# A change to a kernel

A Trainium2 kernel in raw Bass. Each change is traced through the code before it is run; then its result is given, and at the end why.

## The inputs

From the reference program:

~~~python
kernel_name = 'mk_seq_postln_d2_jaxref_r8_9cd775'
~~~

The reference program's inputs, by name, type and shape:

~~~text
L0_attn_x: float32 [1, 2048, 128]
L0_attn_Q_w: float32 [16, 128, 64]
L0_attn_Q_b: float32 [16, 64]
L0_attn_K_w: float32 [16, 128, 64]
L0_attn_K_b: float32 [16, 64]
L0_attn_V_w: float32 [16, 128, 64]
L0_attn_V_b: float32 [16, 64]
L0_attn_O_w: float32 [16, 64, 128]
L0_attn_O_b: float32 [128]
L0_ffn_w1_w: float32 [512, 128]
L0_ffn_w1_s: float32 [512]
L0_ffn_w2_w: float32 [512, 128]
L0_ffn_w2_s: float32 [512]
L0_ffn_h1_w: float32 [512, 512]
L0_ffn_h1_s: float32 [512]
L0_ffn_h2_w: float32 [512, 512]
L0_ffn_h2_s: float32 [512]
L0_ffn_w3_w: float32 [128, 512]
L0_ffn_w3_s: float32 [128]
L1_attn_wq: float32 [128, 128]
L1_attn_bq: float32 [128]
L1_attn_wk: float32 [128, 128]
L1_attn_bk: float32 [128]
L1_attn_wv: float32 [128, 128]
L1_attn_bv: float32 [128]
L1_attn_wo: float32 [128, 128]
L1_attn_bo: float32 [128]
L1_attn_wfq: float32 [128, 128]
L1_attn_bfq: float32 [128]
L1_attn_wfg: float32 [128, 128]
L1_attn_bfg: float32 [128]
L1_attn_up: float32 [16, 1, 8]
L1_attn_uz: float32 [16, 1, 8]
L1_ffn_W: float32 [128, 128]
L1_ffn_b: float32 [128]
L1_ffn_lora_down: float32 [4, 100]
L1_ffn_lora_up: float32 [50, 4]
L1_ffn_down_aux: float32 [100, 128]
L1_ffn_up_aux: float32 [128, 50]
~~~

## The kernel

This version passes the check below. Parts that the changes do not touch are left out, as marked.

~~~python
import math
from contextlib import ExitStack
import numpy as np
import concourse.bass as bass
from concourse import mybir
F32 = mybir.dt.float32
F16 = mybir.dt.float16
BF16 = mybir.dt.bfloat16
ALU = mybir.AluOpType
ACT = mybir.ActivationFunctionType
AX = mybir.AxisListType
P = 128
S = 2048
DM = 128
NT = S // P
QC = 512
NQ = S // QC
H0, D0 = 16, 64
H1, D1 = 16, 8
HID = 512
RP = 4
NEG = -1e30
EPS = 1e-5
HEADROOM = 20.0
assert DM == P and 2 * D0 == P and H1 * D1 == DM
def build(nc, a, out):
    x_dram = a["L0_attn_x"].rearrange("b s d -> (b s) d")
    out_dram = out.rearrange("b s d -> (b s) d")
    persist = ExitStack()
    x_sb = persist.enter_context(nc.sbuf_tensor("x_sb", [P, NT, DM], F32))
    xt = persist.enter_context(nc.sbuf_tensor("xt", [P, S], F32))
    yt = persist.enter_context(nc.sbuf_tensor("yt", [P, S], F32))
    ident = persist.enter_context(nc.sbuf_tensor("ident", [P, P], F32))
    NH = HID // P
    LAYERS = (("w1", NH, 1), ("w2", NH, 1), ("h1", NH, NH), ("h2", NH, NH), ("w3", 1, NH))
    mid = ExitStack()
    wt = {n: mid.enter_context(nc.sbuf_tensor(f"wt_{n}", [P, i, o * P], F32)) for n, o, i in LAYERS}
    sc = {n: mid.enter_context(nc.sbuf_tensor(f"sc_{n}", [P, o], F32)) for n, o, i in LAYERS}
    with ExitStack() as ctx:
        def sb(name, shape, dt=F32):
            return ctx.enter_context(nc.sbuf_tensor(name, shape, dt))
        def psum(name, shape, dt=F32):
            return ctx.enter_context(nc.psum_tensor(name, shape, dt))
        def sem(name):
            return ctx.enter_context(nc.semaphore(name))
        NPAIR = H0 // 2
        NU = NPAIR * NQ
        RING = 6
        LEAD = 20
        EARLY = 8
        wq = sb("wq", [P, 2, D0])
        wk = sb("wk", [P, 2, D0])
        w_part = {n: [sb(f"w{n}_{part}", [P, H0 - 2, D0], F16) for part in ("hi", "lo")] for n in "kq"}
# ... lines 54 to 61 left out
        hi = {n: sb(f"{n}_hi", [P, 2, S], F16) for n in "qk"}
        lo = {n: sb(f"{n}_lo", [P, 2, S], F16) for n in "qk"}
# ... lines 64 to 83 left out
        ps_y = psum("ps_y", [P, QC])
        s_ldx = [sem(f"s_ldx{g}") for g in range(4)]
        s_ldw = {n: sem(f"s_ld_{n}") for n in ("k", "q", "v", "o")}
        s_ld0 = {n: sem(f"s_ld0_{n}") for n in ("k", "q", "v")}
        s_ldf = sem("s_ldf")
        s_cst = sem("s_cst")
        s_xt = sem("s_xt")
        s_xtc = [sem(f"s_xtc{g}") for g in range(4)]
        s_wst = sem("s_wst")
        s_hx = sem("s_hx")
        s_hw = sem("s_hw")
        s_xs = sem("s_xs")
        s_ws = sem("s_ws")
        s_pj = sem("s_pj")
        s_pjh = sem("s_pjh")
        s_pjl = sem("s_pjl")
        s_pjv = sem("s_pjv")
        s_ob = sem("s_ob")
        s_xp = sem("s_xp")
        s_xf = sem("s_xf")
        s_yp = sem("s_yp")
        s_yf = sem("s_yf")
# ... lines 106 to 118 left out
        TURNS = [(u, kt) for u in range(NU) for kt in range(4 * (u % NQ) + 4)]
        TP = len(TURNS) // NPAIR
        FIRST = [TURNS.index((u, 0)) for u in range(NU)] + [len(TURNS)]
        ADDED, n_add = [], 0
        for _, kt in TURNS:
            n_add += kt > 0
            ADDED.append(n_add + (kt == 0))
        def diag(qc, kt):
            return kt - 4 * qc if kt >= 4 * qc else None
# ... lines 128 to 131 left out
        def off(qc, kt):
            j = diag(qc, kt)
            return 0 if j is None or kt < 2 else P * j
        FGROUPS = [(n, o) for n, no, ni in LAYERS for o in (range(no) if ni > 1 else (None,))]
        BLOCKS = [(u, t, c) for u in range(NU) for t in range(4) for c in range(u % NQ + 1)]
        BEND = [sum(4 * (w % NQ + 1) for w in range(u + 1)) for u in range(NU)]
        def width(b):
            u, t, c = BLOCKS[b]
            return P * (t + 1) if c == u % NQ else QC
# ... lines 141 to 186 left out
        SCALED = {}
        BEFORE, PLAN, AFTER = plan()
        AT = {op[:2]: op[2] for op in BEFORE + [op for _, ys in PLAN for op in ys] + AFTER}
        w_stage = {n: raw["h1"][:, 2 * i:2 * i + 2, :].rearrange("p o n -> p (o n)")[:, 0:(H0 - 2) * D0] for i, n in enumerate("kq")}
        def x_bank(g):
            return ps_x[:, g, :] if g < 2 else ps_y[:, :] if g == 2 else ps_o[:, :]
        block = ctx.enter_context(nc.Block())
        @block.sync
        def _(sp):
            def load_x(g):
                sp.dma_start(x_sb[:, 4 * g:4 * g + 4, :],
                             x_dram.rearrange("(t p) d -> p t d", p=P)[:, 4 * g:4 * g + 4, :]).then_inc(s_ldx[g], 16)
# ... lines 199 to 221 left out
            def place_max(u):
                sp.wait_ge(s_yf, AT["mt", u] + 1)
                if u >= 4:
                    sp.wait_ge(s_st, FIRST[u - 3])
                for part in range(2):
                    sp.dma_start(mrow[part:part + 97:32, u % 4, :].rearrange("r (t q) -> r t q", q=P),
                                 maxrow[:, u % 2, part, :]).then_inc(s_mrd[u % 4], 16)
            def place_scale(u):
                sp.wait_ge(s_yf, AT["sum", u] + 1)
                if u >= 2:
                    sp.wait_ge(s_cx, u - 1)
                for t in range(4):
                    sp.dma_start(rbc[:, u % 2, t * P:(t + 1) * P],
                                 rden[32 * t:32 * t + 32, :].rearrange("a (b n) -> a b n", b=1).to_broadcast([32, 4, P]))\
                        .then_inc(s_rb[u % 2], 16)
# ... lines 237 to 242 left out
        def _(pool):
# ... lines 244 to 258 left out
            for g in range(4):
                pool.wait_ge(s_xtc[g], 1)
                if g == 0:
                    pool.wait_ge(s_xt, 4)
                pool.tensor_copy(x_part[:, g, 0, :], xt[:, g * QC:(g + 1) * QC]).then_inc(s_hx, 1)
                pool.wait_ge(s_hx, g + 1)
                pool.tensor_tensor(x_part[:, g, 1, :], xt[:, g * QC:(g + 1) * QC], x_part[:, g, 0, :], ALU.subtract).then_inc(s_xs, 1)
            pool.wait_ge(s_wst, 32)
            for i, n in enumerate("kq"):
                hi_w, lo_w = [part[:, :, :].rearrange("p h d -> p (h d)") for part in w_part[n]]
                pool.tensor_copy(hi_w, w_stage[n]).then_inc(s_hw, 1)
                pool.wait_ge(s_hw, i + 1)
                pool.tensor_tensor(lo_w, w_stage[n], hi_w, ALU.subtract).then_inc(s_ws, 1)
            def scale(u):
                pool.wait_ge(s_oc, u + 1)
                pool.wait_ge(s_rb[u % 2], 64 * (u // 2 + 1))
                if u >= 2:
                    pool.wait_ge(s_yp, AT["yo", u - 2] + 1)
                pool.tensor_tensor(ctxn[:, u % 2, :], pv_raw[:, u % 2, :], rbc[:, u % 2, :], ALU.mult).then_inc(s_cx, 1)
# ... lines 278 to 295 left out
        def _(act):
# ... lines 297 to 299 left out
            for g in (1, 3):
                act.wait_ge(s_xt, g + 1)
                act.activation(xt[:, g * QC:(g + 1) * QC], x_bank(g), ACT.Copy).then_inc(s_xtc[g], 1)
            act.wait_ge(s_ld0["k"], 32)
            act.wait_ge(s_ld0["q"], 32)
# ... lines 305 to 313 left out
            def exps(turn):
                u, kt = TURNS[turn]
                o = off(u % NQ, kt)
                act.wait_ge(s_st, turn + 1)
                if MASKED[turn]:
                    act.wait_ge(s_mk, MASKED[turn])
                if turn >= RING:
                    act.wait_ge(s_pv, turn - RING + 1)
                    act.wait_ge(s_ad, ADDED[turn - RING])
                act.activation(probs[:, turn % RING, :, o:], ps_e[:, turn % 2, :, o:], ACT.Exp, scale=1.0 / math.sqrt(D0))\
                    .then_inc(s_ex, 1)
            def copy_pv(u):
                act.wait_ge(s_pv, FIRST[u + 1])
                if u >= 2:
                    act.wait_ge(s_cx, u - 1)
                act.activation(pv_raw[:, u % 2], ps_o[:, :], ACT.Copy).then_inc(s_oc, 1)
            def empty(op):
                kind, i, n = op
# ... lines 332 to 339 left out
                elif kind == "v":
                    p, g = divmod(i, 4)
                    act.wait_ge(s_yp, n + 1)
                    if p >= 2:
                        act.wait_ge(s_pv, TP * (p - 1))
                    act.activation(v[:, p % 2, 4 * g:4 * g + 4, :].rearrange("p t d -> p (t d)"), ps_y[:, :], ACT.Copy)\
                        .then_inc(s_yf, 1)
                elif kind == "wt":
                    name, o = FGROUPS[i]
                    out = wt[name][:, 0, :] if o is None else wt[name][:, :, o * P:(o + 1) * P]
                    act.wait_ge(s_yp, n + 1)
                    act.activation(out, ps_y[:, :] if o is None else ps_y[:, :].rearrange("p (i q) -> p i q", q=P), ACT.Copy)\
                        .then_inc(s_yf, 1)
            for turn, (u, kt) in enumerate(TURNS):
                exps(turn)
                if turn == 8:
                    act.wait_ge(s_ws, 2)
                    act.dma_start(raw["h1"][:, :, :], a["L0_ffn_h1_w"].rearrange("(t p) i -> p t i", p=P)).then_inc(s_ldf, 16)
                if kt == 1 and u > 0:
                    copy_pv(u - 1)
                for op in PLAN[turn][1]:
                    empty(op)
            copy_pv(NU - 1)
        @block.tensor
        def _(pe):
# ... lines 365 to 380 left out
            def values(out, p, g):
                if g == 0 and p < 2:
                    pe.wait_ge((s_ld0, s_ldw)[p]["v"], 16)
                for t in range(4):
                    mm = pe.matmul(out[:, t * P:(t + 1) * P], xt[:, (4 * g + t) * P:(4 * g + t + 1) * P],
                                   wv[:, 2 * p:2 * p + 2, :].rearrange("m h d -> m (h d)"), start=True, stop=True)
                return mm
            def max_products(b):
# ... lines 389 to 393 left out
                if p > 0 and b == BEND[u - 1] and qc == 0:
                    pe.wait_ge(s_yf, AT["qk", 8 * p + 7] + 1)
                for h in range(2):
                    rows = slice(D0 * h, D0 * h + D0)
# ... lines 398 to 400 left out
            def use_y(op):
                kind, i, n = op
                if n:
                    pe.wait_ge(s_yf, n)
                else:
                    pe.wait_ge(s_xtc[2], 1)
# ... lines 407 to 426 left out
                else:
                    pe.wait_ge(s_cx, i + 1)
                    last = pe.matmul(ps_y[:, :], wo[:, i // NQ, :], ctxn[:, i % 2, :], start=True, stop=True)
                last.then_inc(s_yp, 1)
            def scores(turn, xs):
                u, kt = TURNS[turn]
# ... lines 433 to 457 left out
            def maxima(turn, first):
                u, kt = TURNS[turn]
                o = off(u % NQ, kt)
                for h in range(2):
                    row = 64 * h + 32 * first
                    mm = pe.matmul(ps_e[:, turn % 2, h, o:], negone[row:row + 2, :], mrow[row:row + 2, u % 4, o:],
                                   start=first == 1, stop=first == 0)
                return mm
            def pv(turn):
# ... lines 467 to 470 left out
                if kt == 0:
# ... lines 472 to 475 left out
                    if p > 0 and qc == 0:
                        pe.wait_ge(s_yf, AT["v", 4 * p + 3] + 1)
                for h in range(2):
                    mm = pe.matmul(ps_o[D0 * h:D0 * h + D0, o:], v[:, p % 2, kt, D0 * h:D0 * h + D0],
# ... lines 480 to 483 left out
            def x_features(g):
                pe.wait_ge(s_ldx[g], 16)
                for t in range(4):
                    tr = pe.transpose(x_bank(g)[:, t * P:(t + 1) * P], x_sb[:, 4 * g + t, :], ident[:, :])
                tr.then_inc(s_xt, 1)
            def first_proj(i):
                if i % 2 == 0:
                    pe.wait_ge(s_xtc[i // 2], 1)
                if i >= 4:
                    pe.wait_ge(s_pjl, i - 3)
                proj(ps_e[:, i % 4 // 2, i % 2], 0, i).then_inc(s_pj, 1)
            def first_values(g):
                pe.wait_ge(s_pjl, 5 + g)
                values(ps_e[:, g // 2, g % 2], 0, g).then_inc(s_pj, 1)
            def out_bias():
                pe.wait_ge(s_ldw["o"], 48)
                pe.wait_ge(s_xtc[3], 1)
                for p in range(NPAIR):
                    mm = pe.matmul(ps_o[:, 0:1], wo[:, p, :], bv[:, p:p + 1], start=p == 0, stop=p == NPAIR - 1)
                mm.then_inc(s_ob, 1)
# ... lines 504 to 542 left out
        def _(dve):
            for g in (0, 2):
                dve.wait_ge(s_xt, g + 1)
                dve.tensor_copy(xt[:, g * QC:(g + 1) * QC], x_bank(g)).then_inc(s_xtc[g], 1)
            dve.wait_ge(s_cst, 3)
            dve.wait_ge(s_ld0["k"], 32)
            dve.wait_ge(s_ld0["q"], 32)
            def first_low(i):
                n, c = "kq"[i % 2], i // 2
                cols = slice(c * QC, (c + 1) * QC)
                dve.wait_ge(s_pjh, i + 1)
                dve.scalar_tensor_tensor(lo[n][:, 0, cols], ps_e[:, i % 4 // 2, i % 2], (bk if n == "k" else bq)[:, 0:1],
                                         hi[n][:, 0, cols], ALU.add, ALU.subtract).then_inc(s_pjl, 1)
            def take_max(n, b):
                u, t, c = BLOCKS[b]
# ... lines 558 to 569 left out
            def split_max(u):
                dve.wait_ge(s_xf, BEND[u])
                if u >= 1:
                    dve.wait_ge(s_yp, AT["mt", u - 1] + 1)
                for r in range(2):
                    ins = dve.reduce_max(rowmax[:, :, r, :], maxpart[:, u % 2, :, :, 0:u % NQ + 1], AX.X)
                ins.then_inc(s_rm, 1)
            def empty(op):
                kind, i, n = op
                if kind == "mt":
                    dve.wait_ge(s_yp, n + 1)
                    if i >= 2:
                        dve.wait_ge(s_mrd[(i - 2) % 4], 32 * ((i - 2) // 4 + 1))
                    dve.tensor_copy(maxrow[:, i % 2, 0, :], ps_y[0:16, 0:P]).then_inc(s_mh, 1)
                    dve.wait_ge(s_mh, i + 1)
                    dve.tensor_tensor(maxrow[:, i % 2, 1, :], ps_y[0:16, 0:P], maxrow[:, i % 2, 0, :], ALU.subtract)\
                        .then_inc(s_yf, 1)
                elif kind == "qk":
                    (p, i), c = divmod(i, 8), i % 8 // 2
                    name = "kq"[i % 2]
                    cols = slice(c * QC, (c + 1) * QC)
                    dve.wait_ge(s_hi, 8 * (p - 1) + i + 1)
                    dve.scalar_tensor_tensor(lo[name][:, p % 2, cols], ps_y[:, :], (bk if name == "k" else bq)[:, p:p + 1],
                                             hi[name][:, p % 2, cols], ALU.add, ALU.subtract).then_inc(s_yf, 1)
                elif kind == "sum":
                    dve.wait_ge(s_yp, n + 1)
                    if i >= 1:
                        dve.wait_ge(s_rb[(i - 1) % 2], 64 * ((i - 1) // 2 + 1))
                    dve.reciprocal(rden[:, :], ps_y[:, 0:P]).then_inc(s_yf, 1)
                elif kind == "yo":
                    cols = slice(i % NQ * QC, (i % NQ + 1) * QC)
                    dve.wait_ge(s_yp, n + 1)
                    if i >= NQ:
                        dve.wait_ge(s_yf, AT["yo", i - NQ] + 1)
                    else:
                        dve.wait_ge(s_yi, 1)
                    dve.tensor_tensor(yt[:, cols], yt[:, cols], ps_y[:, :], ALU.add).then_inc(s_yf, 1)
            dve.wait_ge(s_cst, 10)
            first_low(0)
# ... lines 609 to 618 left out
            def first_sums():
                dve.wait_ge(s_ob, 1)
                dve.tensor_tensor(obias[:, :], ps_o[:, 0:1], bo[:, :], ALU.add).then_inc(s_ob, 1)
                dve.wait_ge(s_ob, 2)
                for g in range(4):
                    dve.wait_ge(s_xtc[g], 1)
                dve.tensor_scalar(yt[:, :], xt[:, :], obias[:, 0:1], None, ALU.add).then_inc(s_yi, 1)
            def mask_scores(turn):
                u, kt = TURNS[turn]
                if MASKED[turn]:
                    j, o = diag(u % NQ, kt), off(u % NQ, kt)
                    w = P * (j + 1) - o
                    dve.wait_ge(s_st, turn + 1)
                    x = ps_e[:, turn % 2, :, o:o + w]
                    tri = ahead[:, 2 * P - w:].rearrange("p (a n) -> p a n", a=1).to_broadcast([P, 2, w])
                    dve.tensor_tensor(x, x, tri, ALU.add).then_inc(s_mk, 1)
# ... lines 635 to 647 left out
            for op in AFTER:
                empty(op)
            dve.wait_ge(s_yf, len(AT))
    NC = 4
    KB = S // NC
    HG = 4
    NG = H1 // HG
    HALF = S // 2
    Q_PART, K_PART = (0, 0, 0, 1, 1, 2), (0, 1, 2, 0, 1, 0)
    R_A = len(Q_PART) * D1
    R_W1, R_W0, R_M, R_END = R_A + 6, R_A + 9, R_A + 12, R_A + 14
    assert R_END <= 64
    NJ = 8
    JB = S // NJ
    qd = nc.dram_tensor("q_rows", (H1, R_A, S), BF16, kind="Internal").ap()
    kd = nc.dram_tensor("k_rows", (H1, R_A, S), BF16, kind="Internal").ap()
    ga = nc.dram_tensor("a_rows", (R_W1 - R_A, H1, S), BF16, kind="Internal").ap()
    gd = nc.dram_tensor("w_rows", (R_M - R_W1, NC, H1, S), BF16, kind="Internal").ap()
    l1 = ExitStack()
    v1 = l1.enter_context(nc.sbuf_tensor("v1", [P, NT, H1, D1 + 1], F32))
    krows = l1.enter_context(nc.sbuf_tensor("krows", [P, 2, HG, HALF], BF16))
    qrows = l1.enter_context(nc.sbuf_tensor("qrows", [P, 3, 2, HG, QC], BF16))
    s_q = [l1.enter_context(nc.semaphore(f"s_q{b}")) for b in range(3)]
    s_k = [l1.enter_context(nc.semaphore(f"s_k{b}")) for b in range(2)]
    RANK, DD = a["L1_ffn_lora_down"].shape
    UD = a["L1_ffn_lora_up"].shape[0]
    x1t = yt[:, :].rearrange("p (t d) -> p t d", d=DM)
    end_w = {n: l1.enter_context(nc.sbuf_tensor(f"end_{n}", list(shape), F32)) for n, shape in
             (("wo", (P, DM)), ("bo", (P, DM)), ("b", (P, DM)), ("w", (P, DM)), ("ua", (P, UD)), ("lu", (UD, RANK)),
              ("ld", (RANK, DD)), ("da", (DD, DM)))}
    s_ew = l1.enter_context(nc.semaphore("s_ew"))
    def load_k_chunk(eng, g, c):
        j, at = divmod(c * QC, HALF)
        eng.dma_start(krows[64 * j:64 * j + R_A, g % 2, :, at:at + QC],
                      kd[HG * g:HG * g + HG, :, c * QC:(c + 1) * QC].rearrange("h r s -> r h s")).then_inc(s_k[g % 2], 16)
    def load_k(eng, g):
        for c in range(NQ):
            load_k_chunk(eng, g, c)
    def load_q(eng, u):
        g, qc = divmod(u, NQ)
        for j in range(2):
            for c in range(2):
                eng.dma_start(qrows[64 * j:64 * j + R_A, u % 3, c, :, :],
                              qd[HG * g:HG * g + HG, :, qc * QC:(qc + 1) * QC].rearrange("h r s -> r h s"))\
                    .then_inc(s_q[u % 3], 16)
    def load_g(eng, u):
        g, qc = divmod(u, NQ)
        for j in range(2):
            for c in range(2):
                eng.dma_start(qrows[64 * j + R_A:64 * j + R_W1, u % 3, c, :, :],
                              ga[:, HG * g:HG * g + HG, qc * QC:(qc + 1) * QC]).then_inc(s_q[u % 3], 16)
                eng.dma_start(qrows[64 * j + R_W1:64 * j + R_M, u % 3, c, :, :],
                              gd[:, 2 * j + c, HG * g:HG * g + HG, qc * QC:(qc + 1) * QC]).then_inc(s_q[u % 3], 16)
    with ExitStack() as ctx:
        def sb(name, shape, dt=F32):
            return ctx.enter_context(nc.sbuf_tensor(name, shape, dt))
        def psum(name, shape, dt=F32):
            return ctx.enter_context(nc.psum_tensor(name, shape, dt))
        def sem(name):
            return ctx.enter_context(nc.semaphore(name))
        gate = sb("gate", [P, 2, QC])
        act_a = sb("act_a", [P, NH, QC])
        act_b = x_sb[:, :, :].rearrange("p (i t) d -> p i (t d)", i=NH)
        act_c = sb("act_c", [P, NH, QC])
        stats = sb("stats", [P, 4, 6])
        mv = sb("mv", [P, 4, 2])
        veps = sb("veps", [P, 4])
        root = sb("root", [P, 4])
        rstd = sb("rstd", [P, 4])
        t1 = sb("t1", [P, 4])
        xn = sb("xn", [P, 4, P])
        w1 = {n: sb(f"l1_{n}", [P, DM]) for n in ("wq", "wk", "wv", "wfq", "wfg")}
        col = {n: sb(f"l1_{n}", [P, 1]) for n in ("bq", "bk", "bfq", "bfg", "up", "uz")}
        bv = sb("l1_bv", [P, DM])
        mq = sb("mq", [P, 2, QC])
        mk = sb("mk", [P, 2, QC])
        qs = sb("qs", [P, 2, QC])
        rest = sb("rest", [P, QC])
        parts = {n: sb(f"parts_{n}", [P, 2, 3, QC], BF16) for n in "qk"}
        cgate = sb("cgate", [P, S])
        blk = sb("blk", [P, H1])
# ... lines 729 to 744 left out
        ps_g = [psum(f"ps_g{n}", [P, QC]) for n in range(2)]
        ps_u = [psum(f"ps_u{n}", [P, QC]) for n in range(2)]
        ps_h = [psum(f"ps_h{n}", [P, QC]) for n in range(2)]
        ps_t = psum("ps_t", [P, QC])
        ps_j = psum("ps_j", [P, QC])
        s_w = sem("s_w")
        s_i = sem("s_i")
        s_cr = sem("s_cr")
        s_dv = sem("s_dv")
        s_bl = sem("s_bl")
        s_fb = sem("s_fb")
        s_tp = sem("s_tp")
        s_tf = sem("s_tf")
        s_ve = sem("s_ve")
        s_rt = sem("s_rt")
        s_g = sem("s_g")
        s_ga = sem("s_ga")
        s_u = sem("s_u")
        s_gu = sem("s_gu")
        s_h = sem("s_h")
        s_ha = sem("s_ha")
        s_jp = sem("s_jp")
        s_jf = sem("s_jf")
# ... lines 768 to 784 left out
        T_USES = [("n0", 0)]
# ... lines 786 to 788 left out
        T_AT = {use: 2 * n for n, use in enumerate(T_USES)}
        J_AT = {(kind, c): 4 * c + n for c in range(NQ) for n, kind in enumerate("qkvf")}
        J_AT.update({(kind, NQ - 1): 4 * (NQ - 1) + n for n, kind in enumerate("qfkv")})
        J_FREE = dict(J_AT)
        J_FREE.update({("k", NQ - 1): J_AT["q", NQ - 1] + 1, ("v", NQ - 1): J_AT["q", NQ - 1] + 2})
        U_W = {(c, o): 5 * c + o for c in range(NQ) for o in range(NH + 1)}
        CHUNK = [slice(c * QC, (c + 1) * QC) for c in range(NQ)]
        def j_bank(kind, c):
            return ps_j if c < NQ - 1 else {"q": ps_h[0], "f": ps_h[1], "k": ps_u[0], "v": ps_u[1]}[kind]
        block = ctx.enter_context(nc.Block())
        @block.sync
        def _(sp):
            for n in ("wq", "wk", "wv", "wfq", "wfg"):
                sp.dma_start(w1[n][:, :], a[f"L1_attn_{n}"]).then_inc(s_w, 16)
            with nc.allow_non_contiguous_dma(reason="small columns"):
                for n in ("bq", "bk", "bfq", "bfg"):
# ... lines 805 to 824 left out
            for c in range(NQ):
                for n, dst, split_done, order in (("q", qd, s_pq, Q_PART), ("k", kd, s_pk, K_PART)):
                    sp.wait_ge(split_done, c + 1)
                    for m, part in enumerate(order):
                        sp.dma_start(dst[:, D1 * m:D1 * m + D1, CHUNK[c]], parts[n][:, c % 2, part, :]).then_inc(s_dp[n][c], 16)
                if c == 0:
                    sp.wait_ge(s_dr, 16 * n_d)
# ... lines 832 to 859 left out
        def _(pool):
            pool.memset(blk[:, :], 1.0).then_inc(s_i, 1)
            pool.iota(dj[:, :], pattern=[[1, KB]], base=-(KB // 2), channel_multiplier=0,
                      allow_small_or_imprecise_dtypes=True).then_inc(s_i, 1)
            pool.wait_ge(s_i, 2)
            pool.affine_select(out=blk[:, :], in_=blk[:, :], compare_op=ALU.is_ge, fill=0.0,
# ... lines 866 to 869 left out
            for c in range(NQ):
# ... lines 871 to 874 left out
                pool.wait_ge(s_pd, 3 * c + 1)
                pool.tensor_tensor(qs[:, c % 2], qs[:, c % 2], parts["q"][:, c % 2, 0], ALU.subtract).then_inc(s_pd, 1)
                pool.wait_ge(s_pd, 3 * c + 2)
                pool.tensor_copy(parts["q"][:, c % 2, 1], qs[:, c % 2]).then_inc(s_pd, 1)
                pool.wait_ge(s_pd, 3 * c + 3)
                pool.tensor_tensor(parts["q"][:, c % 2, 2], qs[:, c % 2], parts["q"][:, c % 2, 1], ALU.subtract)\
                    .then_inc(s_pq, 1)
        @block.tensor
        def _(pe):
            def to_tokens(norm, c):
                n = T_AT[norm, c]
                if n:
                    pe.wait_ge(s_tf, n)
                if norm == "n1":
                    pe.wait_ge(s_gu, U_W[c, NH] + 1)
                for t in range(4):
                    tr = pe.transpose(ps_t[:, t * P:(t + 1) * P], yt[:, (4 * c + t) * P:(4 * c + t + 1) * P], ident[:, :])
                tr.then_inc(s_tp, 1)
            def to_features(norm, c):
                pe.wait_ge(s_tf, T_AT[norm, c] + 1)
                for t in range(4):
                    tr = pe.transpose(ps_t[:, t * P:(t + 1) * P], xn[:, t, :] if norm == "n0" else x1t[:, 4 * c + t, :], ident[:, :])
                tr.then_inc(s_tp, 1)
            def gate_up(c, o):
                n = NH * c + o
                if o == 0:
                    pe.wait_ge(s_tf, T_AT["n0", c] + 2)
                if n >= 2:
                    pe.wait_ge(s_ga, n - 1)
                pe.matmul(ps_g[n % 2][:, :], wt["w1"][:, 0, o * P:(o + 1) * P], xt[:, CHUNK[c]], start=True, stop=True)\
                    .then_inc(s_g, 1)
                m = U_W[c, o]
                if m >= 2:
                    pe.wait_ge(s_gu, m - 1)
                pe.matmul(ps_u[m % 2][:, :], wt["w2"][:, 0, o * P:(o + 1) * P], xt[:, CHUNK[c]], start=True, stop=True)\
                    .then_inc(s_u, 1)
            def hidden(c, k, o):
                n = 2 * NH * c + NH * k + o
                if n >= 2:
                    pe.wait_ge(s_ha, n - 1)
                for i in range(NH):
                    if o == 0:
                        if k == 0:
                            pe.wait_ge(s_gu, U_W[c, i] + 1)
                        else:
                            pe.wait_ge(s_ha, 2 * NH * c + i + 1)
                    mm = pe.matmul(ps_h[n % 2][:, :], wt[("h1", "h2")[k]][:, i, o * P:(o + 1) * P],
                                   (act_a, act_b)[k][:, i, :], start=i == 0, stop=i == NH - 1)
                mm.then_inc(s_h, 1)
            def last_layer(c):
                m = U_W[c, NH]
                pe.wait_ge(s_gu, m - 1)
                for i in range(NH):
                    pe.wait_ge(s_ha, 2 * NH * c + NH + i + 1)
                    mm = pe.matmul(ps_u[m % 2][:, :], wt["w3"][:, i, :], act_c[:, i, :], start=i == 0, stop=i == NH - 1)
                mm.then_inc(s_u, 1)
            def project(kind, c):
                n = J_AT[kind, c]
# ... lines 933 to 937 left out
                if kind == "q":
                    if c == 0:
                        pe.wait_ge(s_w, 192)
                    pe.wait_ge(s_tf, T_AT["n1", c] + 2)
                out = j_bank(kind, c)
                if kind == "v":
# ... lines 944 to 985 left out
            pe.wait_ge(s_gl, 1)
            pe.matmul(ps_j[:, 0:1], w1["wfg"][:, :], glo[:, :], start=True, stop=True).then_inc(s_gp, 1)
            project("k", c)
            project("v", c)
# ... lines 990 to 998 left out
                                       skip_group_check=True)
                mm.then_inc(s_pp, 1)
        @block.scalar
        def _(act):
            def square_root(n):
                act.wait_ge(s_ve, n + 1)
                act.activation(root[:, :], veps[:, :], ACT.Sqrt).then_inc(s_rt, 1)
            def features_out(norm, c):
                act.wait_ge(s_tp, T_AT[norm, c] + 2)
                act.activation(xt[:, CHUNK[c]], ps_t[:, :], ACT.Copy).then_inc(s_tf, 1)
            def silu(c, o):
                n = NH * c + o
                act.wait_ge(s_g, n + 1)
                if n >= 2:
                    act.wait_ge(s_gu, U_W[divmod(n - 2, NH)] + 1)
                act.activation(gate[:, n % 2, :], ps_g[n % 2][:, :], ACT.Silu, scale=sc["w1"][:, o:o + 1]).then_inc(s_ga, 1)
            def gelu(c, k, o):
                n = 2 * NH * c + NH * k + o
                act.wait_ge(s_h, n + 1)
                if o == 0 and c > 0:
                    if k == 0:
                        act.wait_ge(s_h, 2 * NH * c)
                    else:
                        act.wait_ge(s_u, U_W[c - 1, NH] + 1)
                act.activation((act_b, act_c)[k][:, o, :], ps_h[n % 2][:, :], ACT.Gelu,
                               scale=sc[("h1", "h2")[k]][:, o:o + 1]).then_inc(s_ha, 1)
            def projected(kind, c):
                act.wait_ge(s_jp, J_AT[kind, c] + 1)
                if kind == "q":
                    if c >= 2:
                        act.wait_ge(s_qs, c - 1)
                    act.activation(mq[:, c % 2], j_bank(kind, c)[:, :], ACT.Identity, bias=col["bq"][:, 0:1]).then_inc(s_jf, 1)
                elif kind == "k":
                    if c >= 2:
                        act.wait_ge(s_pk, c - 1)
                    act.activation(mk[:, c % 2], j_bank(kind, c)[:, :], ACT.Identity, bias=col["bk"][:, 0:1]).then_inc(s_jf, 1)
                else:
                    act.activation(cgate[:, CHUNK[c]], j_bank(kind, c)[:, :], ACT.Copy).then_inc(s_jf, 1)
            square_root(0)
            features_out("n0", 0)
# ... lines 1039 to 1076 left out
            for m in (1, 0):
                act.wait_ge(s_pp, 2 - m)
                act.activation(sig[:, m], ps_g[m][:, 0:JB], ACT.Sigmoid).then_inc(s_sg, 1)
            for n, src, ready in (("a", na, 1), ("w1", f1, 1), ("w0", f0, 2)):
                act.wait_ge(s_na if n == "a" else s_f, ready)
                act.activation(gparts[n][:, 0], src[:, :, :], ACT.Copy).then_inc(s_hi[n], 1)
            for n, src in (("a", na), ("w1", f1), ("w0", f0)):
                act.wait_ge(s_re[n], 1)
                act.activation(gparts[n][:, 1], src[:, :, :], ACT.Copy).then_inc(s_hi[n], 1)
        @block.vector
        def _(dve):
            done = [0]
            def link(ins):
                done[0] += 1
                ins.then_inc(s_dv, 1)
                dve.wait_ge(s_dv, done[0])
            def norm(name, c):
                n = T_AT[name, c]
                dve.wait_ge(s_tp, n + 1)
                for t in range(4):
                    ins = dve.bn_stats(stats[:, t, :], ps_t[:, t * P:(t + 1) * P])
                link(ins)
                for t in range(4):
                    ins = dve.bn_aggr(mv[:, t, :], stats[:, t, :])
                link(ins)
                dve.tensor_scalar(veps[:, :], mv[:, :, 1], EPS, None, ALU.add).then_inc(s_ve, 1)
                dve.wait_ge(s_rt, n // 2 + 1)
                dve.wait_ge(s_ve, n // 2 + 1)
                link(dve.reciprocal(rstd[:, :], root[:, :]))
                link(dve.tensor_tensor(t1[:, :], rstd[:, :], rstd[:, :], ALU.mult))
                link(dve.tensor_tensor(t1[:, :], t1[:, :], veps[:, :], ALU.mult))
                link(dve.tensor_scalar(t1[:, :], t1[:, :], -0.5, 1.5, ALU.mult, ALU.add))
                link(dve.tensor_tensor(rstd[:, :], rstd[:, :], t1[:, :], ALU.mult))
                for t in range(4):
                    ins = dve.tensor_scalar(xn[:, t, :] if name == "n0" else x1t[:, 4 * c + t, :],
                                            ps_t[:, t * P:(t + 1) * P], mv[:, t, 0:1], rstd[:, t:t + 1],
                                            ALU.subtract, ALU.mult)
                ins.then_inc(s_tf, 1)
            def gated(c, o):
                n, m = NH * c + o, U_W[c, o]
                dve.wait_ge(s_u, m + 1)
                dve.wait_ge(s_ga, n + 1)
                if c > 0 and o == 0:
                    dve.wait_ge(s_h, 2 * NH * (c - 1) + NH)
                dve.scalar_tensor_tensor(act_a[:, o, :], ps_u[m % 2][:, :], sc["w2"][:, o:o + 1], gate[:, n % 2, :],
                                         ALU.mult, ALU.mult).then_inc(s_gu, 1)
            def residual(c):
                m = U_W[c, NH]
                dve.wait_ge(s_u, m + 1)
                dve.scalar_tensor_tensor(yt[:, CHUNK[c]], ps_u[m % 2][:, :], sc["w3"][:, 0:1], xt[:, CHUNK[c]],
                                         ALU.mult, ALU.add).then_inc(s_gu, 1)
            def query(c):
                dve.wait_ge(s_jf, J_AT["q", c] + 1)
                dve.reduce_sum(glop[:, c:c + 1], mq[:, c % 2], AX.X)
                if c >= 2:
                    dve.wait_ge(s_pq, c - 1)
                dve.tensor_scalar(qs[:, c % 2], mq[:, c % 2], 1.0 / math.sqrt(D1), None, ALU.mult).then_inc(s_qs, 1)
            def key(c):
                dve.wait_ge(s_jf, J_FREE["k", c] + 1)
                src, dst = mk[:, c % 2], parts["k"][:, c % 2]
                if c >= 2:
                    dve.wait_ge(s_dp["k"][c - 2], 96)
                link(dve.tensor_copy(dst[:, 0], src))
                link(dve.tensor_tensor(rest[:, :], src, dst[:, 0], ALU.subtract))
                link(dve.tensor_copy(dst[:, 1], rest[:, :]))
                dve.tensor_tensor(dst[:, 2], rest[:, :], dst[:, 1], ALU.subtract).then_inc(s_pk, 1)
                dve.wait_ge(s_pk, c + 1)
            def value(c):
                dve.wait_ge(s_jp, J_AT["v", c] + 1)
                for t in range(4):
                    ins = dve.tensor_tensor(v1[:, 4 * c + t, :, 0:D1],
                                            j_bank("v", c)[:, t * P:(t + 1) * P].rearrange("p (h d) -> p h d", d=D1),
                                            bv[:, :].rearrange("p (h d) -> p h d", d=D1), ALU.add)
                ins.then_inc(s_jf, 1)
            norm("n0", 0)
            dve.memset(v1[:, :, :, D1:D1 + 1], 1.0)
            dve.memset(crow[0:1, 3, :], 1.0).then_inc(s_cr, 1)
            dve.memset(crow[0:1, 4, :], -1.0).then_inc(s_cr, 1)
            link(dve.memset(slide[:, :, :, :], 0.0))
            dve.wait_ge(s_i, 4)
            link(dve.tensor_tensor(dj2[:, :], dj[:, :], dj[:, :], ALU.mult))
            dve.tensor_copy(crow[0:1, 0, :], dj2[:, :]).then_inc(s_cr, 1)
            dve.tensor_copy(crow[0:1, 2, :], dj[:, :]).then_inc(s_cr, 1)
            dve.wait_ge(s_cr, 4)
            dve.tensor_tensor(crow[0:1, 1, :], dj2[:, :], crow[0:1, 0, :], ALU.subtract).then_inc(s_cr, 1)
            dve.wait_ge(s_w, 192)
            for m, n in enumerate(("up", "uz")):
                dve.tensor_scalar(slide[:, m, :, NJ - 1:5 * NJ - 1:NJ], blk[:, :].rearrange("p (t h) -> p t h", h=HG), col[n][:, 0:1], None, ALU.mult).then_inc(s_bl, 1)
            dve.tensor_tensor(fbias[:, :], col["bfg"][:, :], col["bfq"][:, :], ALU.add).then_inc(s_fb, 1)
            dve.wait_ge(s_fb, 1)
            for c in range(NQ):
                for o in range(NH):
                    gated(c, o)
                if c > 0:
                    norm("n1", c - 1)
                if c + 1 < NQ:
                    norm("n0", c + 1)
                if c > 0:
                    query(c - 1)
                    key(c - 1)
                    value(c - 1)
                residual(c)
            c = NQ - 1
            norm("n1", c)
            query(c)
            dve.wait_ge(s_qs, c + 1)
            link(dve.reduce_sum(glo[:, :], glop[:, :], AX.X))
            dve.tensor_scalar(glo[:, :], glo[:, :], 1.0 / S, None, ALU.mult).then_inc(s_gl, 1)
            dve.wait_ge(s_gp, 1)
            dve.tensor_tensor(cbias[:, :], ps_j[:, 0:1], fbias[:, :], ALU.add).then_inc(s_cb, 1)
# ... lines 1187 to 1208 left out
    ctxt = l1.enter_context(nc.sbuf_tensor("ctxt", [P, NT, DM], F32))
    with ExitStack() as ctx:
        def sb(name, shape, dt):
            return ctx.enter_context(nc.sbuf_tensor(name, shape, dt))
        def psum(name, shape, dt=F32):
            return ctx.enter_context(nc.psum_tensor(name, shape, dt))
        def sem(name):
            return ctx.enter_context(nc.semaphore(name))
        NU = NG * NQ
        TU = NT // 2
        EU = TU * HG
        BU = HG * 4 * NC
        LEAD = 8
        SLOTS = 2 * HG
# ... lines 1223 to 1248 left out
        ps_y = psum("ps_y1", [P, QC])
# ... lines 1250 to 1255 left out
        s_yf = sem("s_yf1")
# ... lines 1257 to 1278 left out
        STEPS = (("ct", 0), ("ct", 1), ("wo", 0), ("wo", 1), ("xt", 0), ("xt", 1), ("ct", 2), ("ff", 0), ("wo", 2),
                 ("ff", 1), ("xt", 2), ("ff", 2), ("ct", 3), ("wo", 3), ("xt", 3), ("ff", 3))
        STEP = {key: n for n, key in enumerate(STEPS)}
        PE_SLOT = {(0, 1): ("wo", 0), (0, 3): ("wo", 1), (2, 1): ("xt", 0), (2, 3): ("xt", 1), (3, 1): ("ct", 2),
                   (3, 3): ("ff", 0), (4, 1): ("wo", 2), (4, 3): ("ff", 1), (6, 1): ("xt", 2), (7, 1): ("ff", 2)}
        NORMS = (("wo", 0), ("wo", 1), ("ff", 0), ("wo", 2), ("ff", 1), ("ff", 2), ("wo", 3), ("ff", 3))
        NORM = {key: n for n, key in enumerate(NORMS)}
        def specials(turn):
            u, a = divmod(turn, TU)
            if turn < 0:
                return [("mt", 0)]
            return [("fin", u - 1)] * (a == 2 and u > 0) + [("mt", u + 1)] * (a == TU - 1 and u + 1 < NU)
# ... lines 1291 to 1313 left out
        PLAN = plan()
        BEFORE, TURNS = PLAN[0], PLAN[1:]
        Y_OF = {op[:2]: op[2] for ops in PLAN for op in ops if op[0] in ("fin", "mt")}
        Y_LAST = 1 + max(op[-1] for ops in PLAN for op in ops if op[0] != "x")
        X_OPS = sum(op[0] == "x" for ops in PLAN for op in ops)
        Y_OF["fin", NU - 1] = Y_LAST
        X_DONE, Y_DONE = {}, {}
# ... lines 1321 to 1332 left out
            def place_max(u):
                sp.wait_ge(s_yf, Y_OF["mt", u] + 1)
                for j in range(2):
                    row = 64 * j + R_M
                    sp.dma_start(qrows[row:row + 2, u % 3, :, :, :].rearrange("r c h (t q) -> r (c h t) q", q=P),
                                 maxrow[:, u % 2, :]).then_inc(s_mrd[u % 2], 16)
# ... lines 1339 to 1356 left out
            def over_tokens(bias):
                return bias[:, :].rearrange("p (a d) -> p a d", a=1).to_broadcast([P, 4, DM])
# ... lines 1359 to 1367 left out
            def chained(ins):
                steps[0] += 1
                ins.then_inc(s_pn, 1)
                pool.wait_ge(s_pn, steps[0])
            def refine(kind, c):
                m = NORM[kind, c] % 2
                pool.wait_ge(s_sd, NORM[kind, c] + 1)
                root = pool.tensor_tensor(rstd[:, m], veps[:, m], power[:, :], ALU.pow)
                if c < NQ - 1:
                    chained(root)
                    chained(pool.tensor_tensor(newton[:, :], rstd[:, m], rstd[:, m], ALU.mult))
                    chained(pool.tensor_tensor(newton[:, :], newton[:, :], veps[:, m], ALU.mult))
                    chained(pool.tensor_scalar(newton[:, :], newton[:, :], -0.5, 1.5, ALU.mult, ALU.add))
                    root = pool.tensor_tensor(rstd[:, m], rstd[:, m], newton[:, :], ALU.mult)
                root.then_inc(s_rt, 1)
                pool.wait_ge(s_rt, NORM[kind, c] + 1)
            def residual(c):
                pool.wait_ge(s_nx, 4 * c + 4)
                pool.tensor_tensor(x1t[:, 4 * c:4 * c + 4, :], x_sb[:, 4 * c:4 * c + 4, :], over_tokens(end_w["b"]), ALU.add)\
                    .then_inc(s_rb, 1)
# ... lines 1388 to 1401 left out
            def exps(e):
                turn, hh = divmod(e, HG)
                act.wait_ge(s_st, e + 1)
                if turn >= 2:
                    act.wait_ge(s_pv, 2 * (turn - 1))
                act.activation(probs[:, HG * (turn % 2) + hh], ps_e[:, e % 2], ACT.Exp).then_inc(s_ex, 1)
            def copy_pv(u):
                act.wait_ge(s_pv, 2 * TU * (u + 1))
                if u >= 2:
                    act.wait_ge(s_yp, Y_OF["fin", u - 2] + 1)
                act.activation(pv_raw[:, u % 2], ps_o[:, :], ACT.Copy).then_inc(s_oc, 1)
            def copy_step(kind, c):
                act.wait_ge(s_tq, STEP[kind, c] + 1)
                act.activation(ct[:, c % 2] if kind == "ct" else xt[:, c * QC:(c + 1) * QC], ps_x[:, STEP[kind, c] % 2, :],
                               ACT.Copy).then_inc(s_te, 1)
# ... lines 1417 to 1433 left out
            def max_block(out, b):
                u, n = divmod(b, BU)
                (hh, t), k = divmod(n // NC, 4), n % NC
                j, c = k % 2, k // 2
                if n == 0:
                    pe.wait_ge(s_q[u % 3], 192 * (u // 3 + 1))
                    pe.wait_ge(s_k[u // NQ % 2], 16 * NQ * (u // NQ // 2 + 1))
                return pe.matmul(out, qrows[64 * j:64 * j + R_M, u % 3, c, hh, t * P:(t + 1) * P],
                                 krows[64 * j:64 * j + R_M, u // NQ % 2, hh, c * KB:(c + 1) * KB],
                                 start=True, stop=True)
# ... lines 1444 to 1466 left out
            def scores(turn, hh):
                u, at = divmod(turn, TU)
                e = HG * turn + hh
                if at == 0 and hh == 0:
                    pe.wait_ge(s_mrd[u % 2], 32 * (u // 2 + 1))
                if e >= 2:
                    pe.wait_ge(s_ex, e - 1)
                for j in range(2):
                    mm = pe.matmul(ps_e[:, e % 2, j], krows[64 * j:64 * j + R_END, u // NQ % 2, hh, at * P:(at + 1) * P],
                                   qrows[64 * j:64 * j + R_END, u % 3, at * P // KB, hh, :], start=True, stop=True)
                mm.then_inc(s_st, 1)
            def pv(turn, j):
                u, at = divmod(turn, TU)
                pe.wait_ge(s_ex, HG * turn + HG)
                if at == 0 and j == 0 and u > 0:
                    pe.wait_ge(s_oc, u)
                for hh in range(HG):
                    mm = pe.matmul(ps_o[32 * hh:32 * hh + D1 + 1, :], v1[:, TU * j + at, HG * (u // NQ) + hh, :],
                                   probs[:, HG * (turn % 2) + hh, j, :], start=at == 0 and j == 0,
                                   stop=at == TU - 1 and j == 1, skip_group_check=True)
                mm.then_inc(s_pv, 1)
            def weight_step(n):
                if n == 0:
                    pe.wait_ge(s_ew, 128)
                    for i, (name, rows, cols) in enumerate((("w", P, DM), ("ua", P, UD), ("lu", UD, RANK), ("ld", RANK, DD))):
                        pe.transpose(ps_e[0:cols, i // 2, i % 2, 0:rows], end_w[name][:, :], ident[0:rows, 0:rows])\
                            .then_inc(s_lp, 1)
                    return
                pe.wait_ge(s_lc, 3 + n)
                lhs, rhs = ((ld_t, end_w["da"]), (lu_t, inner), (outer, ua_t))[n - 1]
                rows = (RANK, UD, P)[n - 1]
                pe.matmul(ps_e[0:rows, (n - 1) // 2, (n - 1) % 2, P:2 * P], lhs[:, :], rhs[:, :], start=True, stop=True)\
                    .then_inc(s_lp, 1)
# ... lines 1500 to 1600 left out
            def link(ins):
                linked[0] += 1
                ins.then_inc(s_dv, 1)
                dve.wait_ge(s_dv, linked[0])
            def copy_step(kind, c):
                n = STEP[kind, c]
                dve.wait_ge(s_tq, n + 1)
                if kind == "ct" and c >= 2:
                    dve.wait_ge(s_tq, STEP["wo", c - 2] + 1)
                dve.tensor_copy(ct[:, c % 2] if kind == "ct" else xt[:, c * QC:(c + 1) * QC], ps_x[:, n % 2, :]).then_inc(s_te, 1)
# ... lines 1611 to 1628 left out
            def refine(kind, c):
                m = NORM[kind, c] % 2
                dve.wait_ge(s_rt, NORM[kind, c] + 1)
                link(dve.scalar_tensor_tensor(t1[:, m], veps[:, m], -0.5, rstd[:, m], ALU.mult, ALU.mult))
                link(dve.tensor_tensor(t1[:, m], t1[:, m], rstd[:, m], ALU.mult))
                link(dve.scalar_tensor_tensor(rstd[:, m], t1[:, m], 1.5, rstd[:, m], ALU.add, ALU.mult))
            def normalize(kind, c):
                m = NORM[kind, c] % 2
                if c < NQ - 1:
                    dve.wait_ge(s_rt, NORM[kind, c] + 1)
                for t in range(4):
                    ins = dve.tensor_scalar(x_sb[:, 4 * c + t, :], x_sb[:, 4 * c + t, :], mv[:, m, t, 0:1],
                                            rstd[:, m, t:t + 1], ALU.subtract, ALU.mult)
                    if kind == "wo":
                        ins.then_inc(s_nx, 1)
                if kind == "ff":
                    ins.then_inc(s_no, 1)
# ... lines 1646 to 1680 left out
def kernel(**inputs):
# ... lines 1682 to 1685 left out
    for name in sorted(inputs):
        v = np.ascontiguousarray(inputs[name])
        arrays[f"in_{name}"] = v
        args[name] = nc.dram_tensor(f"in_{name}", v.shape, mybir.dt.from_np(v.dtype), kind="ExternalInput").ap()
    out = nc.dram_tensor("out_0", (1, S, DM), F32, kind="ExternalOutput").ap()
# ... lines 1691 to 1694 left out
~~~

## The check

Each version is built for the chip and then run in the instruction-level simulator with its race detector on. The run must end, and the outputs must be finite and agree with the reference within bounds. A version can fail by a data race, a semaphore race, a deadlock, NaN or inf, wrong values, a read of memory that it has not written, or a refusal by the build. The simulator fills memory that was never written with NaN and refuses most reads of bytes that still belong to an earlier tile.

## Change 1, to the kernel above

~~~diff
--- before.py
+++ after.py
@@ -34,7 +34,8 @@
     NH = HID // P
     LAYERS = (("w1", NH, 1), ("w2", NH, 1), ("h1", NH, NH), ("h2", NH, NH), ("w3", 1, NH))
     mid = ExitStack()
-    wt = {n: mid.enter_context(nc.sbuf_tensor(f"wt_{n}", [P, i, o * P], F32)) for n, o, i in LAYERS}
+    wt = {n: mid.enter_context(nc.sbuf_tensor(f"wt_{n}", [P, i, o * P], F32)) for n, o, i in LAYERS if i > 1}
+    wt_part = {n: [mid.enter_context(nc.sbuf_tensor(f"wt_{n}_{part}", [P, HID], F16)) for part in ("hi", "lo")] for n in ("w1", "w2")}
     sc = {n: mid.enter_context(nc.sbuf_tensor(f"sc_{n}", [P, o], F32)) for n, o, i in LAYERS}
     with ExitStack() as ctx:
         def sb(name, shape, dt=F32):
@@ -90,6 +91,7 @@
         s_xt = sem("s_xt")
         s_xtc = [sem(f"s_xtc{g}") for g in range(4)]
         s_wst = sem("s_wst")
+        s_fh = sem("s_fh")
         s_hx = sem("s_hx")
         s_hw = sem("s_hw")
         s_xs = sem("s_xs")
@@ -346,10 +348,12 @@
                         .then_inc(s_yf, 1)
                 elif kind == "wt":
                     name, o = FGROUPS[i]
-                    out = wt[name][:, 0, :] if o is None else wt[name][:, :, o * P:(o + 1) * P]
                     act.wait_ge(s_yp, n + 1)
-                    act.activation(out, ps_y[:, :] if o is None else ps_y[:, :].rearrange("p (i q) -> p i q", q=P), ACT.Copy)\
-                        .then_inc(s_yf, 1)
+                    if o is None:
+                        act.activation(wt_part[name][0][:, :], ps_y[:, :], ACT.Copy).then_inc(s_fh, 1)
+                    else:
+                        act.activation(wt[name][:, :, o * P:(o + 1) * P], ps_y[:, :].rearrange("p (i q) -> p i q", q=P), ACT.Copy)\
+                            .then_inc(s_yf, 1)
             for turn, (u, kt) in enumerate(TURNS):
                 exps(turn)
                 if turn == 8:
@@ -591,6 +595,10 @@
                     dve.wait_ge(s_hi, 8 * (p - 1) + i + 1)
                     dve.scalar_tensor_tensor(lo[name][:, p % 2, cols], ps_y[:, :], (bk if name == "k" else bq)[:, p:p + 1],
                                              hi[name][:, p % 2, cols], ALU.add, ALU.subtract).then_inc(s_yf, 1)
+                elif kind == "wt" and FGROUPS[i][1] is None:
+                    hi_w, lo_w = wt_part[FGROUPS[i][0]]
+                    dve.wait_ge(s_fh, 1 + i)
+                    dve.tensor_tensor(lo_w[:, :], ps_y[:, :], hi_w[:, :], ALU.subtract).then_inc(s_yf, 1)
                 elif kind == "sum":
                     dve.wait_ge(s_yp, n + 1)
                     if i >= 1:
@@ -716,6 +724,8 @@
         rstd = sb("rstd", [P, 4])
         t1 = sb("t1", [P, 4])
         xn = sb("xn", [P, 4, P])
+        x_hi = sb("x_hi", [P, QC], F16)
+        x_lo = sb("x_lo", [P, QC], F16)
         w1 = {n: sb(f"l1_{n}", [P, DM]) for n in ("wq", "wk", "wv", "wfq", "wfg")}
         col = {n: sb(f"l1_{n}", [P, 1]) for n in ("bq", "bk", "bfq", "bfg", "up", "uz")}
         bv = sb("l1_bv", [P, DM])
@@ -755,6 +765,8 @@
         s_fb = sem("s_fb")
         s_tp = sem("s_tp")
         s_tf = sem("s_tf")
+        s_xh = sem("s_xh")
+        s_xl = sem("s_xl")
         s_ve = sem("s_ve")
         s_rt = sem("s_rt")
         s_g = sem("s_g")
@@ -885,6 +897,9 @@
                 n = T_AT[norm, c]
                 if n:
                     pe.wait_ge(s_tf, n)
+                    kind, last = T_USES[n // 2 - 1]
+                    if kind == "n0":
+                        pe.wait_ge(s_xl, last + 1)
                 if norm == "n1":
                     pe.wait_ge(s_gu, U_W[c, NH] + 1)
                 for t in range(4):
@@ -895,19 +910,22 @@
                 for t in range(4):
                     tr = pe.transpose(ps_t[:, t * P:(t + 1) * P], xn[:, t, :] if norm == "n0" else x1t[:, 4 * c + t, :], ident[:, :])
                 tr.then_inc(s_tp, 1)
+            def first_layer(out, name, o):
+                hi_w, lo_w = [part[:, o * P:(o + 1) * P] for part in wt_part[name]]
+                pe.matmul(out[:, :], hi_w, x_hi[:, :], start=True, stop=False)
+                pe.matmul(out[:, :], hi_w, x_lo[:, :], start=False, stop=False)
+                return pe.matmul(out[:, :], lo_w, x_hi[:, :], start=False, stop=True)
             def gate_up(c, o):
                 n = NH * c + o
                 if o == 0:
-                    pe.wait_ge(s_tf, T_AT["n0", c] + 2)
+                    pe.wait_ge(s_xl, c + 1)
                 if n >= 2:
                     pe.wait_ge(s_ga, n - 1)
-                pe.matmul(ps_g[n % 2][:, :], wt["w1"][:, 0, o * P:(o + 1) * P], xt[:, CHUNK[c]], start=True, stop=True)\
-                    .then_inc(s_g, 1)
+                first_layer(ps_g[n % 2], "w1", o).then_inc(s_g, 1)
                 m = U_W[c, o]
                 if m >= 2:
                     pe.wait_ge(s_gu, m - 1)
-                pe.matmul(ps_u[m % 2][:, :], wt["w2"][:, 0, o * P:(o + 1) * P], xt[:, CHUNK[c]], start=True, stop=True)\
-                    .then_inc(s_u, 1)
+                first_layer(ps_u[m % 2], "w2", o).then_inc(s_u, 1)
             def hidden(c, k, o):
                 n = 2 * NH * c + NH * k + o
                 if n >= 2:
@@ -1005,6 +1023,10 @@
                 act.activation(root[:, :], veps[:, :], ACT.Sqrt).then_inc(s_rt, 1)
             def features_out(norm, c):
                 act.wait_ge(s_tp, T_AT[norm, c] + 2)
+                if norm == "n0":
+                    if c > 0:
+                        act.wait_ge(s_u, U_W[c - 1, NH - 1] + 1)
+                    act.activation(x_hi[:, :], ps_t[:, :], ACT.Copy).then_inc(s_xh, 1)
                 act.activation(xt[:, CHUNK[c]], ps_t[:, :], ACT.Copy).then_inc(s_tf, 1)
             def silu(c, o):
                 n = NH * c + o
@@ -1112,6 +1134,9 @@
                                             ps_t[:, t * P:(t + 1) * P], mv[:, t, 0:1], rstd[:, t:t + 1],
                                             ALU.subtract, ALU.mult)
                 ins.then_inc(s_tf, 1)
+            def low_part(c):
+                dve.wait_ge(s_xh, c + 1)
+                dve.tensor_tensor(x_lo[:, :], ps_t[:, :], x_hi[:, :], ALU.subtract).then_inc(s_xl, 1)
             def gated(c, o):
                 n, m = NH * c + o, U_W[c, o]
                 dve.wait_ge(s_u, m + 1)
@@ -1149,6 +1174,7 @@
                                             bv[:, :].rearrange("p (h d) -> p h d", d=D1), ALU.add)
                 ins.then_inc(s_jf, 1)
             norm("n0", 0)
+            low_part(0)
             dve.memset(v1[:, :, :, D1:D1 + 1], 1.0)
             dve.memset(crow[0:1, 3, :], 1.0).then_inc(s_cr, 1)
             dve.memset(crow[0:1, 4, :], -1.0).then_inc(s_cr, 1)
@@ -1174,6 +1200,9 @@
                 if c > 0:
                     query(c - 1)
                     key(c - 1)
+                if c + 1 < NQ:
+                    low_part(c + 1)
+                if c > 0:
                     value(c - 1)
                 residual(c)
             c = NQ - 1
~~~

### Trace

1. Hunks in order.
 - `wt` keeps only h1, h2 and w3. New `wt_part` holds hi and lo F16 [P, 512] for w1 and w2.
 - `s_fh` is added.
 - ACT `empty("wt")`: for w1/w2 it writes hi from ps_y and increments `s_fh`.
 - DVE `empty` gains a branch that writes lo and increments `s_yf`.
 - `x_hi`, `x_lo` F16 [P, 512], `s_xh` and `s_xl` are added.
 - `to_tokens` gains a wait on `s_xl`.
 - `first_layer` has three matmuls. `gate_up` uses it and waits on `s_xl` in place of `s_tf`.
 - `features_out` writes `x_hi` first. `low_part` is defined and called for chunk 0, and for c+1 between `key` and `value`.

2. Names. `FGROUPS` gives (w1, None) at 0, (w2, None) at 1, then h1 and h2 with o 0..3, and (w3, 0), because w3 has ni = 4. All remaining `wt[...]` reads name h1, h2 or w3, and w3 passes `if i > 1`. No printed read of `wt["w1"]` or `wt["w2"]` survives.

3. Weight split in ps_y. ACT waits `s_yp` n+1, writes hi and gives `s_fh` 1 for i=0, 2 for i=1. DVE waits `s_fh` 1+i, so its read of ps_y follows ACT's read, and hi is complete. Does `s_yf` keep its count? One increment per op remains, now from DVE. PE's `use_y` waits `pe.wait_ge(s_yf, n)` before overwriting, so neither reader is overtaken. Which ops appear in PLAN and in which order, and DVE's loop over them, lie in left-out lines. The printed qk branch already has DVE wait for ACT's `s_hi` in the same handoff.

4. Operands. ACT and DVE read F32 PSUM and write F16 SBUF; the narrow-write rule concerns PSUM outputs only. DVE has one PSUM input and one SBUF input. Each matmul has F16 on both sides, 128 rows and 512 output columns, which is one bank.

5. Accumulation in `first_layer`: start True/False, False/False, False/True on one bank. `ps_g[n % 2]` and `ps_u[m % 2]` are separate banks, so no other group clears the bits midway. The increment sits on the third matmul, and matmuls complete in program order.

6. Values. hi plus lo carries about 22 bits, and the dropped lo*lo term is about 2^-22. Normalized x lies far below F16's maximum. For weights near 0.05, lo can be subnormal with step 6e-8, an error near 3e-8. That is small beside fp32-style tolerances, though the exact bound is not printed.

7. Space. Four 1 KiB F16 tensors replace two 2 KiB ones. Layer 1 grows by 2 KiB. The total includes left-out buffers and cannot be formed.

8. Reuse of `x_hi` for c=1: ACT waits `s_u` U_W[0,3]+1 = 4, the w2 product of o=3. All eight products of chunk 0 precede it on PE. For c=3 the value is 5*2+3+1 = 14, again the last gate_up of chunk 2. `x_lo` is written after `s_xh` c+1, which follows that same wait. Both WARs close.

9. Reuse of ps_t. For n=2 the previous use is `T_USES[0]` = n0,0, so PE waits `s_tf` 2 and `s_xl` 1. ACT's second read and DVE's read are both finished. For a use after n0,3, the wait is `s_xl` 4. The calls of `low_part` give 1, 2, 3, 4, so every value is reached.

10. The removed wait `s_tf` T_AT+2 in `gate_up`. PE no longer reads xt there, but `residual(c)` reads xt[CHUNK[c]] on DVE. Is ACT's xt write still ordered? DVE runs another `norm` before `residual(c)`. For c=0 it is n0,1: its `s_tp` 3 comes from a `to_tokens` that waited `s_tf` 2, which includes `features_out("n0", 0)`. For c=3 it is `norm("n1", 2)`; its use comes after n0,3 in DVE's own order, so it carries the same chain. Ordered.

11. Deadlock. DVE at c=0: gated 0..3, norm n0,1, then `low_part(1)`. ACT's new wait `s_u` 4 needs gate_up(0,3), which depends on gated(0,1) and silus before it; DVE's norm came after all four gated calls, so the count is there. At c=1: norm n1,0, norm n0,2, query, key, `low_part(2)`, value(0). The f projection of chunk 0 uses ps_j after v, so it depends on value(0). If ACT or PE placed that projection ahead of the n0,2 feature step, a cycle would form. Those loops are in lines left out, so this cannot be decided. The call before `value` leaves q and k, which DVE waited for anyway.

12. ps_t read by two engines. ACT's `activation(x_hi[:, :], ps_t[:, :], ...)` releases `s_xh`, then ACT reads ps_t again for xt. DVE, waiting for `s_xh` 1, reads ps_t for x_lo. Does anything order these two reads? No wait lies between them; they can overlap on all four quadrants of one bank. The Trainium skill's PSUM page states that ScalarE and VectorE reads of one bank and quadrant at once collide and can return wrong data on hardware.

13. Does that fail this check? No byte is written by either access, so there is no read-write or write-write race, and the simulated values stay the same in any order. A detector that counts read-read bank overlap would report it at chunk 0. The printed lines do not show which rule the detector has. This remains the principal risk.

14. First reads. x_hi and x_lo are fully written before `s_xl` 1, and PE's first `gate_up` waits for it. hi_w and lo_w are written in layer 0, before the next Block. No unwritten bytes are found.

15. Weighing. Data dependencies, counts and accumulation close. The riskiest new access is DVE's ps_t read beside ACT's second read: its overwrite is closed by `pe.wait_ge(s_xl, last + 1)` with `pe.wait_ge(s_tf, n)`, but its bank overlap is not closed. Next is the hidden position of projections. The forecast is a pass, with a bank-conflict report as the leading alternative.

Verdict before the run: it passes the check (chance of passing: 62 in 100).

### Result

The version failed with a data race.

~~~text
PsumBankConflict: PSUM bank conflict (core 0): DVE READ(ps_t) and the earlier Activation READ(ps_t) both use PSUM bank 6, partitions 0-31, and nothing orders them: the earlier instruction is Activation instruction #468 and engine DVE is only synchronized with Activation instructions through #467.
Prior Instruction I-11543 : ACT Activation out=[dt.float32@xt_set:[[2048, 128], [1, 512]]] in=[dt.float32@ps_t_set:[[512, 128], [1, 512]], 0, 1, 0] func=ActivationFunctionType.Copy  update:S[s_tf]++1
Current Instruction I-11776 : DVE TensorTensor wait:S[s_xh]>=1 out=[dt.float16@x_lo_set:[[512, 128], [1, 512]]] in=[dt.float32@ps_t_set:[[512, 128], [1, 512]], dt.float16@x_hi_set:[[512, 128], [1, 512]]] op=AluOpType.subtract  update:S[s_xl]++1
~~~

## Trying a fix

Step 12 found this fault. The earlier read, Activation #468, is the `xt` copy; `s_xh` vouches only through #467, the `x_hi` copy. The last ACT read of `ps_t` must release DVE, so the `xt` copy moves first.

~~~diff
--- before.py
+++ after.py
@@ -1024,9 +1024,9 @@
             def features_out(norm, c):
                 act.wait_ge(s_tp, T_AT[norm, c] + 2)
+                act.activation(xt[:, CHUNK[c]], ps_t[:, :], ACT.Copy).then_inc(s_tf, 1)
                 if norm == "n0":
                     if c > 0:
                         act.wait_ge(s_u, U_W[c - 1, NH - 1] + 1)
                     act.activation(x_hi[:, :], ps_t[:, :], ACT.Copy).then_inc(s_xh, 1)
-                act.activation(xt[:, CHUNK[c]], ps_t[:, :], ACT.Copy).then_inc(s_tf, 1)
             def silu(c, o):
                 n = NH * c + o
~~~

With `xt` copied first, `s_xh` covers both ACT reads before `x_lo` is formed. `s_tf` now rises before the `x_hi` read, but `to_tokens` also waits for `s_xl`, which follows `s_xh`, before it overwrites `ps_t`. No semaphore total or buffer size changes. The remaining risk is a fault that the first message hid, likely in the left-out order of projections and feature steps, or in the output bounds. A pass is likely. Chance of passing: 85 in 100.

The patched version passed the check.

The pass confirms that, with `xt` copied first, `s_xh` covers both ACT reads of `ps_t`; the patched version was not run on a chip. It cures the fault and keeps the whole change. It gives up the chance to form `x_hi` before the `xt` copy, so that DVE's read cannot overlap that copy. An added `dve.wait_ge(s_tf, T_AT["n0", c] + 2)` in `low_part` is another place to mend.

## Why change 1 failed

The deciding rule is on the Trainium skill's PSUM page: accesses by two engines to one bank and quadrant have to be ordered, reads against reads included.

Before the change each fill of `ps_t` had one reader, DVE for the token transposes and ACT for the feature transposes. The readers' `s_tp` waits and PE's `s_tf` waits stood between them.

On a chip the fault would matter whenever the reads overlap. The page reports a collision error for ScalarE read with VectorE read, and mostly wrong data. This kernel was not run on a chip.

The trace in hindsight. Step 12 found the exact pair and cited the right rule. Step 13's "No byte is written by either access, so there is no read-write or write-write race" is true, but it does not clear the pair, because the detector also reports two unordered reads by two engines of one bank and quadrant. Step 13 left the detector's rule open, and the printed check does not state it. The skill page counts reads against reads, and `low_part` waits on `s_xh` alone, so the evidence at hand pointed to a conflict before the run. Step 15 then forecast a pass while stating that the overlap "is not closed".

Step 9 is correct about the later overwrite, but that protects against PE, not against the other reader. The counts in steps 8 and 9 hold on recount: `s_u` 4 and 14, and `s_xl` 1 to 4. Step 11's possible cycle was left undecided. The patched version keeps the same call order and ran to the end, so it has no such cycle.

To carry over. When a change makes a second engine read or write a PSUM tile, check that every access another engine makes to that bank and quadrant, reads included, is ordered either before or after it. A semaphore raised by the first of two reads does not cover the second.
